# A change to a kernel

A Trainium2 kernel in raw Bass. Each change is traced through the code before it is run; then its result is given, and at the end why.

## The inputs

From the reference program:

~~~python
kernel_name = 'mk_adaln_d2_jaxref_r8_8f4403'
~~~

The reference program's inputs, by name, type and shape:

~~~text
L0_attn_x: float32 [2, 1024, 128]
L0_attn_w_qkv: float32 [384, 128]
L0_attn_w_proj: float32 [128, 128]
L0_attn_b_proj: float32 [128]
L0_attn_lambda_q1: float32 [4]
L0_attn_lambda_k1: float32 [4]
L0_attn_lambda_q2: float32 [4]
L0_attn_lambda_k2: float32 [4]
L0_attn_sub_norm_w: float32 [8]
L0_ffn_Wqkv: float32 [6, 128, 3072]
L0_ffn_q_scale: float32 [6, 64]
L0_ffn_k_scale: float32 [6, 64]
L0_ffn_Wo: float32 [6, 1024, 128]
L0_ffn_ln_g: float32 [6, 128]
L0_ffn_ln_b: float32 [6, 128]
L0_ffn_W1: float32 [6, 128, 682]
L0_ffn_b1: float32 [6, 682]
L0_ffn_W2: float32 [6, 341, 128]
L0_ffn_b2: float32 [6, 128]
L0_c: float32 [2, 128]
L0_wmod: float32 [128, 768]
L1_attn_Wq: float32 [128, 1024]
L1_attn_Wk: float32 [128, 1024]
L1_attn_Wv: float32 [128, 1024]
L1_attn_Wo: float32 [1024, 128]
L1_attn_bo: float32 [128]
L1_ffn_router_indices: int32 [256, 2]
L1_ffn_routing_weights: float32 [256, 8]
L1_ffn_gate_up_proj: float32 [8, 128, 256]
L1_ffn_gate_up_proj_bias: float32 [8, 256]
L1_ffn_down_proj: float32 [8, 128, 128]
L1_ffn_down_proj_bias: float32 [8, 128]
L1_c: float32 [2, 128]
L1_wmod: float32 [128, 768]
~~~

## The kernel

This version passes the check below. Parts that the changes do not touch are left out, as marked.

~~~python
from contextlib import ExitStack
import numpy as np
import concourse.bass as bass
from concourse import mybir
ALU = mybir.AluOpType
ACT = mybir.ActivationFunctionType
AX = mybir.AxisListType
F32 = mybir.dt.float32
BF16 = mybir.dt.bfloat16
I32 = mybir.dt.int32
ds = bass.ds
P = 128
D = 128
BATCHES, N = 2, 1024
# ... lines 15 to 18 left out
HEADS_B, DH, W = 16, 64, 32
INNER = HEADS_B * DH
# ... lines 21 to 24 left out
GROUP = 512
GROUPS = BATCHES * N // GROUP
# ... lines 27 to 35 left out
TERMS = 6
# ... lines 37 to 40 left out
HEADS_C = 16
FLOOR_C = 0.001
# ... lines 43 to 48 left out
def rotary_constants():
    half = np.arange(0, DH, 2, dtype=np.float32)
    inv_freq = (1.0 / np.float32(10000.0) ** (half / np.float32(DH))).astype(np.float32)
# ... lines 52 to 54 left out
    base = ((half + np.float32(0.4 * DH)) / np.float32(1.4 * DH)).astype(np.float32)
# ... lines 56 to 59 left out
    sin[:, :DH // 2] *= -1
    inv = np.float32(1.0) / scale
    table = np.stack([cos * scale, sin * scale, cos * inv, sin * inv]).astype(np.float32)
    return np.ascontiguousarray(table.reshape(4, TILES_PER_BATCH, P, DH).transpose(2, 0, 1, 3))
# ... lines 64 to 66 left out
    before = np.where(k >= a, 0.0, -1e30)
# ... lines 68 to 74 left out
def layer_norm(nc, tag, res, src, dst, scale, shift, groups, width, eps, update=None, staggered=False):
    mean_mat, ident = res["mean_mat"], res["ident"]
    chunks = width // P
    with nc.cleanup_on_exit(), ExitStack() as ctx:
        def sb(name, shape, dt=F32):
            return ctx.enter_context(nc.sbuf_tensor(tag + name, shape, dt))
# ... lines 81 to 102 left out
        def _(pe):
# ... lines 104 to 108 left out
            for n in range(len(groups)):
# ... lines 110 to 118 left out
                for c in range(chunks):
                    last_mm = pe.matmul(ps_spread[n % 2][:, P * c:P * c + P], inv_sd[n % 2][:, c:c + 1].to_broadcast([P, P]), ident[:], start=True, stop=True)
# ... lines 121 to 131 left out
        def _(dve):
            for n, (at, batch) in enumerate(groups):
                if update is None:
                    dve.sem_inc(updated, 1)
                else:
                    other, gain = update
                    dve.scalar_tensor_tensor(out=src[:, at:at + width], in0=other[:, at:at + width], scalar=gain[:, batch:batch + 1],
                                             in1=src[:, at:at + width], op0=ALU.mult, op1=ALU.add).then_inc(updated, 1)
# ... lines 140 to 146 left out
            for n, (at, batch) in enumerate(groups):
# ... lines 148 to 154 left out
                dve.tensor_tensor(normed[n % 2][:], centred[n % 2][:], ps_spread[n % 2][:, 0:width], ALU.mult).then_inc(normed_ready, 1)
                dve.wait_ge(normed_ready, n + 1)
                if staggered:
                    dve.tensor_scalar(dst[0:64, at:at + width], normed[n % 2][0:64], scale[0:64, batch:batch + 1], shift[0:64, batch:batch + 1],
                                      ALU.mult, ALU.add)
                    dve.tensor_scalar(dst[64:P, at + 1:at + 1 + width], normed[n % 2][64:P], scale[64:P, batch:batch + 1], shift[64:P, batch:batch + 1],
                                      ALU.mult, ALU.add).then_inc(done, 1)
                else:
                    dve.tensor_scalar(dst[:, at:at + width], normed[n % 2][:], scale[:, batch:batch + 1], shift[:, batch:batch + 1],
                                      ALU.mult, ALU.add).then_inc(done, 1)
STATE_GROUPS = [(group_column(n), n // 2) for n in range(GROUPS)]
def load_and_modulate(nc, res, x_in, consts_in, c_in, wmod_in):
    x, ident, mod = res["x"], res["ident"], res["mod"]
    with nc.cleanup_on_exit(), ExitStack() as ctx:
        def sb(name, shape, dt=F32):
            return ctx.enter_context(nc.sbuf_tensor("p_" + name, shape, dt))
# ... lines 171 to 195 left out
        def _(sp):
# ... lines 197 to 200 left out
            sp.dma_start(res["causal"][:], consts_in["causal"]).then_inc(consts_loaded, 16)
# ... lines 202 to 238 left out
        def _(dve):
# ... lines 240 to 252 left out
            dve.tensor_scalar(negative[:], gates, -1.0, None, ALU.mult).then_inc(steps, 1)
            dve.tensor_scalar(sign[:], gates, 0.0, 2.0, ALU.is_ge, ALU.mult).then_inc(steps, 1)
            dve.wait_ge(steps, 6)
            dve.tensor_scalar(mod[:, :, 1::3, :], raw[:, :, 1::3, :], 1.0, None, ALU.add).then_inc(steps, 1)
# ... lines 257 to 260 left out
            dve.scalar_tensor_tensor(out=mod[:, :, 2::3, :], in0=sign[:], scalar=-1.0, in1=size[:], op0=ALU.add, op1=ALU.mult).then_inc(steps, 1)
def project_maps(nc, res, h, ins):
    ident = res["ident"]
    terms_q, terms_k, v_aug = res["terms_q"], res["terms_k"], res["v_aug"]
    with nc.cleanup_on_exit(), ExitStack() as ctx:
        def sb(name, shape, dt=F32):
            return ctx.enter_context(nc.sbuf_tensor("q_" + name, shape, dt))
# ... lines 268 to 298 left out
        def _(sp):
            sp.dma_start(w_rows[:, 0:3, :], ins["L0_attn_w_qkv"].rearrange("(a p) n -> p a n", p=P)).then_inc(loaded, 16)
            sp.dma_start(w_rows[:, 3, :], ins["L0_attn_w_proj"]).then_inc(loaded, 16)
            for i, name in enumerate(("q1", "k1", "q2", "k2")):
                sp.dma_start(lam_in[:, i, :], ins["L0_attn_lambda_" + name].rearrange("(o n) -> o n", o=1).to_broadcast([P, HD_A])).then_inc(small_loaded, 16)
# ... lines 304 to 306 left out
            for i, (to, names) in enumerate(((terms_q, TERMS_Q), (terms_k, TERMS_K))):
                rows = to.rearrange("(b m) (d t) n -> t b (m d) n", b=BATCHES, t=TERMS)
# ... lines 309 to 311 left out
                for t, name in enumerate(names):
                    for b in range(BATCHES):
                        sp.dma_start(rows[t, b], split[name][i][:, b * N:b * N + N]).then_inc(terms_out, 16)
# ... lines 315 to 340 left out
        def _(act):
            for G in range(2 * GROUPS):
                i, n = divmod(G, GROUPS)
                cols = slice(GROUP * n, GROUP * n + GROUP)
                act.wait_ge(qk_ready, G + 1)
                act.activation(split["hi"][i][:, cols], ps_qk[G % 2][:], ACT.Copy).then_inc(hi_ready, 1)
                act.wait_ge(rest_ready, G + 1)
                act.activation(split["mid"][i][:, cols], rest[G % 2][:], ACT.Copy).then_inc(mid_ready, 1)
# ... lines 349 to 355 left out
        def _(dve):
            dve.wait_ge(w_turned, 1)
            dve.tensor_copy(w_t[:], ps_w[:, 0:3, :]).then_inc(w_held, 1)
            for G in range(2 * GROUPS):
                i, n = divmod(G, GROUPS)
                cols = slice(GROUP * n, GROUP * n + GROUP)
# ... lines 362 to 364 left out
                dve.tensor_tensor(rest[G % 2][:], ps_qk[G % 2][:], split["hi"][i][:, cols], ALU.subtract).then_inc(rest_ready, 1)
                dve.wait_ge(mid_ready, G + 1)
                dve.tensor_tensor(split["lo"][i][:, cols], rest[G % 2][:], split["mid"][i][:, cols], ALU.subtract).then_inc(lo_ready, 1)
            dve.wait_ge(small_loaded, 16 * (4 + HEADS_A + 1))
            dve.tensor_tensor(lam_products[:], lam_in[:, 0::2, :], lam_in[:, 1::2, :], ALU.mult).then_inc(lam_steps, 1)
            dve.wait_ge(lam_steps, 1)
            dve.tensor_reduce(lam_sums[:], lam_products[:], AX.X, ALU.add).then_inc(lam_steps, 1)
# ... lines 372 to 374 left out
            dve.tensor_scalar(res["minus_lam"][:], res["minus_lam"][:], -LAMBDA_INIT, None, ALU.add).then_inc(lam_steps, 1)
            dve.tensor_scalar(res["w_proj"][:], ps_w[:, 3, :], norm_w[:, 0:1], (1.0 - LAMBDA_INIT) * SHRINK, ALU.mult, ALU.mult).then_inc(lam_steps, 1)
            gate = res["mod"][:, 0, 2, :]
            dve.tensor_scalar(res["gated_bias"][:], gate, res["proj_bias"][:, 0:1], None, ALU.mult).then_inc(lam_steps, 1)
def join_maps(nc, res):
    x, joined, head_mean, ident = res["x"], res["joined"], res["head_mean"], res["ident"]
    with nc.cleanup_on_exit(), ExitStack() as ctx:
        def sb(name, shape, dt=F32):
            return ctx.enter_context(nc.sbuf_tensor("j_" + name, shape, dt))
# ... lines 384 to 426 left out
        def _(dve):
# ... lines 428 to 432 left out
            def join(n):
# ... lines 434 to 437 left out
                dve.tensor_tensor(mean[n % 2][:], joined[b][:, 0, :, lo:lo + GROUP], ps_inv[:], ALU.mult).then_inc(mean_ready, 1)
                dve.wait_ge(mean_ready, n + 1)
                dve.scalar_tensor_tensor(out=diff[n % 2][:], in0=mean[n % 2][:, 1], scalar=res["minus_lam"][:, 0:1], in1=mean[n % 2][:, 0],
                                         op0=ALU.mult, op1=ALU.add).then_inc(diff_ready, 1)
# ... lines 442 to 445 left out
            def keep(n):
# ... lines 447 to 451 left out
                dve.scalar_tensor_tensor(out=kept[n % 2][:], in0=ps_ms[:].unsqueeze(3).to_broadcast([P, CH, HEADS_A, VD_A]), scalar=OVERFLOW_A,
                                         in1=inv_rms[n % 2][:].unsqueeze(3).to_broadcast([P, CH, HEADS_A, VD_A]),
                                         op0=ALU.is_lt, op1=ALU.mult).then_inc(kept_ready, 1)
            def update(n):
                at = group_column(n)
                dve.wait_ge(gated_ready, n + 1)
                dve.tensor_tensor(x[:, at:at + GROUP], x[:, at:at + GROUP], gated[n % 2][:], ALU.add).then_inc(x_ready, 1)
            invert(0)
            for n in range(GROUPS):
# ... lines 461 to 467 left out
                dve.tensor_tensor(normed[n % 2][:], diff[n % 2][:], ps_kept[:], ALU.mult).then_inc(normed_ready, 1)
# ... lines 469 to 472 left out
        def _(act):
            def widen(n):
# ... lines 475 to 477 left out
                act.activation(inv_wide[n % 2][:].rearrange("p s c h e -> p (s c h) e"),
                               inv[n % 2][:].rearrange("p s c h -> p (s c h)").unsqueeze(2).to_broadcast([P, 2 * CH * HEADS_A, VD_A]), ACT.Copy).then_inc(inv_widened, 1)
# ... lines 480 to 537 left out
def attention_maps(nc, res):
    terms_q, terms_k, v_aug, joined, ident = res["terms_q"], res["terms_k"], res["v_aug"], res["joined"], res["ident"]
    ident_b = res["ident_b"]
    with nc.cleanup_on_exit(), ExitStack() as ctx:
        def sb(name, shape, dt=F32):
            return ctx.enter_context(nc.sbuf_tensor("a_" + name, shape, dt))
        def pb(name, shape, dt=F32):
            return ctx.enter_context(nc.psum_tensor("a_" + name, shape, dt))
# ... lines 546 to 564 left out
        ps_max = [pb(f"ps_max{i}", [P, N]) for i in range(2)]
        ps_scoresT = pb("ps_scoresT", [P, 3 * 512])
        ps_out = pb("ps_out", [P, 512])
# ... lines 568 to 598 left out
        def _(sp):
# ... lines 600 to 606 left out
            def rows(p):
# ... lines 608 to 626 left out
            rows(0)
            for p in range(PAIRS_A):
# ... lines 629 to 634 left out
                if p + 1 < PAIRS_A:
                    rows(p + 1)
# ... lines 637 to 758 left out
def local_blocks(nc, res, wts):
    y, z, ident, ident_b, mean_mat = res["y"], res["z"], res["ident"], res["ident_b"], res["mean_mat"]
    rope_base, band, inner_tile = res["rope_base"], res["band"], res["inner_tile"]
    PAIRS = HEADS_B // 2
    with nc.cleanup_on_exit(), ExitStack() as ctx:
        def sb(name, shape, dt=F32):
            return ctx.enter_context(nc.sbuf_tensor("b_" + name, shape, dt))
        def pb(name, shape, dt=F32):
            return ctx.enter_context(nc.psum_tensor("b_" + name, shape, dt))
# ... lines 768 to 770 left out
        w_o = sb("w_o", [P, PAIRS, D])
# ... lines 772 to 775 left out
        head_scale = sb("head_scale", [P, 4, DH])
        rope = sb("rope", [P, 2 * 4 * TILES_PER_BATCH, DH])
# ... lines 778 to 780 left out
        rot_q = sb("rot_q", [P, HEADS_B, DH])
        rot_k = sb("rot_k", [P, HEADS_B, DH])
        turned_q = sb("turned_q", [P, HEADS_B, DH])
        turned_k = sb("turned_k", [P, HEADS_B, DH])
# ... lines 785 to 789 left out
        qT = sb("qT", [P, PAIRS, P])
        kT = [sb(f"kT{i}", [P, PAIRS, 2, W + P]) for i in range(2)]
# ... lines 792 to 801 left out
        outT = sb("outT", [P, PAIRS, P])
# ... lines 803 to 810 left out
        psQ = pb("psQ", [P, INNER])
        psK = pb("psK", [P, INNER])
        psS = pb("psS", [P, INNER])
        psD = [pb(f"psD{i}", [P, 512]) for i in range(2)]
# ... lines 815 to 845 left out
        kT_held = sem("kT_held")
# ... lines 847 to 886 left out
        def stream(eng, step, middle=None, mlp=None):
# ... lines 888 to 914 left out
        def _(sp):
# ... lines 916 to 920 left out
            def load_scales(l):
                for i, name in ((0, "q_scale"), (2, "k_scale")):
                    row = wts[name][ds(l, 1)]
                    sp.dma_start(head_scale[:, i, :], row.to_broadcast([P, DH])).then_inc(scales_in, 16)
                    sp.dma_start(head_scale[:, i + 1, 0:DH // 2], row[:, DH // 2:DH].to_broadcast([P, DH // 2])).then_inc(scales_in, 16)
                    sp.dma_start(head_scale[:, i + 1, DH // 2:DH], row[:, 0:DH // 2].to_broadcast([P, DH // 2])).then_inc(scales_in, 16)
# ... lines 927 to 963 left out
        def _(pool):
            pool.memset(kT[0][:], 0.0).then_inc(zeroed, 1)
            pool.memset(kT[1][:], 0.0).then_inc(zeroed, 1)
# ... lines 967 to 978 left out
            def tables(l):
                pool.wait_ge(scales_in, 16 * 6 * (l + 1))
                for i in range(4):
                    pool.tensor_tensor(rope[:, ds(l % 2 * TABLES + i * T8, T8), :], rope_base[:, i],
                                       head_scale[:, i:i + 1, :].to_broadcast([P, T8, DH]), ALU.mult).then_inc(rope_ready, 1)
# ... lines 984 to 986 left out
            def step(l, b, s, par, lags, ahead=None):
                T = l * TILES + b * T8 + s
                def add(rot, turned, parts, added):
                    pool.wait_ge(parts, 2 * T + 2)
                    pool.tensor_tensor(turned[:], rot[:], turned[:], ALU.add).then_inc(added, 1)
                def unit(rot, turned, added, ready, used, lo):
# ... lines 993 to 995 left out
                    pool.tensor_tensor(rot[:], turned[:], inv_norm[:, lo:lo + HEADS_B].unsqueeze(2).to_broadcast([P, HEADS_B, DH]),
                                       ALU.mult).then_inc(ready, 1)
                if 2 in lags:
# ... lines 999 to 1007 left out
                    for j in (2, 3):
                        rows = slice(W * j, W * j + W)
                        pool.tensor_tensor(probsT[W * j - W:W * j, :, rows], packed[rows], ones[rows].unsqueeze(2).to_broadcast([W, HEADS_B, W]),
                                           ALU.mult).then_inc(high_back_ready, 1)
                        pool.wait_ge(high_back_ready, 2 * (T - 2) + j - 1)
                if 0 in lags:
# ... lines 1014 to 1019 left out
                    add(rot_q, turned_q, parts_q_ready, sum_q_ready)
                    tokens_of((b * T8 + s + 1) % TILES, 1 - par)
                    unit(rot_q, turned_q, sum_q_ready, unit_q_ready, qT_half, 0)
                if 1 in lags:
                    pool.wait_ge(inv_sum_ready, T)
                    for c in range(2):
                        pool.tensor_tensor(probs[:, :, c, :], probs[:, :, c, :],
                                           inv_sum[:].unsqueeze(2).to_broadcast([P, HEADS_B, W]), ALU.mult).then_inc(probs_ready, 1)
                if 0 in lags:
                    pool.wait_ge(parts_k_ready, 2 * T + 2)
                    for half in range(2):
                        heads = slice(8 * half, 8 * half + 8)
                        pool.tensor_tensor(turned_k[:, heads], rot_k[:, heads], turned_k[:, heads], ALU.add).then_inc(sum_k_ready, 1)
# ... lines 1033 to 1035 left out
                        pool.tensor_tensor(rot_k[:, heads], turned_k[:, heads],
                                           inv_norm[:, HEADS_B + 8 * half:HEADS_B + 8 * half + 8].unsqueeze(2).to_broadcast([P, 8, DH]),
                                           ALU.mult).then_inc(unit_k_ready, 1)
# ... lines 1039 to 1042 left out
        def _(act):
# ... lines 1044 to 1055 left out
            def step(l, b, s, par, lags, ahead=None):
                T = l * TILES + b * T8 + s
                if 1 in lags:
                    act.wait_ge(scores_ready, T - 1)
                    act.wait_ge(kT_held, 4 * (T - 1))
                    act.activation(kT[1 - par][:, :, :, 0:W].rearrange("p a s k -> p (a s) k"),
                                   kT[par][:, :, :, P:P + W].rearrange("p a s k -> p (a s) k"),
                                   ACT.Copy, scale=inner_tile[:, ds(tile_at(b, s, 1), 1)]).then_inc(kT_old, 1)
                    for half in range(2):
                        act.wait_ge(qT_half, 2 * (T - 1) + half + 1)
                        act.activation(qT[:, 4 * half:4 * half + 4, :].rearrange("p a b -> p (a b)"), psD[half][:], ACT.Copy).then_inc(qT_held, 1)
# ... lines 1067 to 1077 left out
                if 1 in lags:
                    for half in range(2):
                        act.wait_ge(kT_half, 2 * (T - 1) + half + 1)
                        for side in range(2):
                            rows = slice(64 * side, 64 * side + 64)
                            act.activation(kT[1 - par][rows, 4 * half:4 * half + 4, side, W:W + P],
                                           psD[half][rows, :].rearrange("p (a b) -> p a b", b=P), ACT.Copy).then_inc(kT_held, 1)
# ... lines 1085 to 1125 left out
        def _(pe):
# ... lines 1127 to 1138 left out
            def spread(l, b, n):
                pe.wait_ge(inv_sd_ready, l * GROUPS + 2 * b + n + 1)
                for c in range(GROUP // P):
                    last_mm = pe.matmul(ps_norm[n][:, P * c:P * c + P], inv_sd[:, c:c + 1].to_broadcast([P, P]), ident[:], start=True, stop=True)
                last_mm.then_inc(spread_ready, 1)
            def step(l, b, s, par, lags, ahead=None):
# ... lines 1145 to 1148 left out
                def turn(src, unit, parts, held, done):
                    for half in range(2):
# ... lines 1151 to 1153 left out
                        for pair in range(4 * half, 4 * half + 4):
                            last_mm = pe.transpose(psD[half][:, P * (pair % 4):P * (pair % 4) + P],
                                                   src[:, 2 * pair:2 * pair + 2, :].rearrange("p a b -> p (a b)"), ident[:])
# ... lines 1157 to 1177 left out
                if 1 in lags:
                    if 2 in lags:
                        pe.wait_ge(z_ready, T - 2)
                    for half in range(2):
                        pe.matmul(psS[:, 512 * half:512 * half + 512].rearrange("p (a b) -> p a b", b=2 * W), ident_b[:],
                                  band[:, ds(tile_at(b, s, 1), 1), :].to_broadcast([P, 8, 2 * W]), start=True, stop=False, skip_group_check=True)
                    pe.wait_ge(qT_held, 2 * T)
                    pe.wait_ge(kT_old, T)
                    for half in range(2):
                        pe.wait_ge(kT_held, 4 * (T - 1) + 2 * half + 2)
                        for pair in range(4 * half, 4 * half + 4):
                            for j in range(P // W):
                                last_mm = pe.matmul(psS[W * j:W * j + W, P * pair:P * pair + P].rearrange("p (a b) -> p a b", b=2 * W),
                                                    qT[:, pair, W * j:W * j + W],
                                                    kT[1 - par][:, pair, :, W * j:W * j + 2 * W],
                                                    start=False, stop=True, skip_group_check=True)
                    last_mm.then_inc(scores_ready, 1)
                if 2 in lags:
# ... lines 1196 to 1200 left out
                    if 1 in lags:
                        pe.wait_ge(kT_held, 4 * T)
                    else:
                        pe.wait_ge(outT_held, 2 * (T - 2))
                    for half in range(2):
                        for pair in range(4 * half, 4 * half + 4):
                            for side in range(2):
                                head = 2 * pair + side
                                rows = slice(64 * side, 64 * side + 64)
                                at = P * (pair % 4)
                                pe.matmul(psD[half][rows, at:at + P], v[par][:, DH * head:DH * head + DH], probsT[:, head, :],
                                          start=(pair % 4 == 0), stop=False, skip_group_check=True)
                        for pair in range(4 * half, 4 * half + 4):
                            for side in range(2):
                                head = 2 * pair + side
                                rows = slice(64 * side, 64 * side + 64)
                                at = P * (pair % 4)
                                last_mm = pe.matmul(psD[half][rows, at:at + W], v_edge[par][:, DH * head:DH * head + DH], edgeT[:, head, :],
# ... lines 1219 to 1225 left out
                if 0 in lags:
                    for half in range(2):
                        if 2 in lags:
                            pe.wait_ge(outT_held, 2 * (T - 2) + half + 1)
                        elif 1 in lags:
                            pe.wait_ge(kT_held, 4 * T)
# ... lines 1232 to 1235 left out
                if 2 in lags:
# ... lines 1237 to 1243 left out
                    for pair in range(PAIRS):
                        last_mm = pe.matmul(psS[:, 0:P], w_o[:, pair, :], outT[:, pair, :], start=(pair == 0), stop=(pair == PAIRS - 1))
# ... lines 1246 to 1282 left out
        def _(dve):
# ... lines 1284 to 1296 left out
            def scale(l, b, n):
# ... lines 1298 to 1300 left out
                dve.scalar_tensor_tensor(out=scaled[:], in0=centred[:], scalar=vecs[:, 0:1], in1=ps_norm[n], op0=ALU.mult, op1=ALU.mult).then_inc(scaled_ready, 1)
            def step(l, b, s, par, lags, ahead=None):
                T = l * TILES + b * T8 + s
                def rotary_cos(ps, rot, parts, halfT, tab):
                    dve.wait_ge(halfT, 2 * T)
                    dve.tensor_tensor(rot[:], ps[:].rearrange("p (h d) -> p h d", d=DH),
                                      rope[:, ds(l % 2 * TABLES + tab * T8 + s, 1), :].to_broadcast([P, HEADS_B, DH]), ALU.mult).then_inc(parts, 1)
                def rotary_sin(ps, turned, parts, tab):
                    swapped = ps[:].rearrange("p (h s d) -> p h s d", s=2, d=DH // 2)[:, :, ::-1, :]
                    table = rope[:, ds(l % 2 * TABLES + (tab + 1) * T8 + s, 1), :].to_broadcast([P, HEADS_B, DH]).rearrange("p h (s d) -> p h s d", s=2)
                    dve.tensor_tensor(turned[:].rearrange("p h (s d) -> p h s d", s=2), swapped, table, ALU.mult).then_inc(parts, 1)
                def squared_norm(squares, squared, lo):
                    dve.wait_ge(squared, T + 1)
                    dve.tensor_reduce(norm2[:, lo:lo + HEADS_B], squares[:].rearrange("p (h d) -> p h d", d=DH), AX.X, ALU.add).then_inc(norm2_ready, 1)
# ... lines 1315 to 1332 left out
                if 1 in lags:
# ... lines 1334 to 1336 left out
                    rows = probs[:].rearrange("p h c k -> p h (c k)")
                    dve.tensor_tensor(rows, scores, row_max[:].unsqueeze(2).to_broadcast([P, HEADS_B, 2 * W]), ALU.subtract).then_inc(shifted_ready, 1)
# ... lines 1339 to 1343 left out
                if 1 in lags:
                    dve.wait_ge(exp_ready, T)
                    dve.tensor_reduce(row_sum[:], rows, AX.X, ALU.add).then_inc(sum_ready, 1)
# ... lines 1347 to 1352 left out
                def add_projection():
                    dve.wait_ge(wo_ready, T - 1)
                    at = column(tile_at(b, s, 2))
                    dve.tensor_tensor(z[0:64, ds(at, P)], y[0:64, ds(at, P)], psS[0:64, 0:P], ALU.add)
                    dve.tensor_tensor(z[64:P, ds(at + 1, P)], y[64:P, ds(at + 1, P)], psS[64:P, 0:P], ALU.add).then_inc(z_ready, 1)
# ... lines 1358 to 1360 left out
                if 1 in lags:
# ... lines 1362 to 1368 left out
                    for j in range(P // W):
                        rows = slice(W * j, W * j + W)
                        dve.transpose(probsT[rows, :, rows], probs[rows, :, 1, :]).then_inc(probsT_ready, 1)
# ... lines 1372 to 1377 left out
            def mlp(l, b, begun, ended):
                for n in range(2):
# ... lines 1380 to 1383 left out
                    for c, (lo, size) in enumerate(CHUNKS):
                        dve.wait_ge(up_ready, 3 * G + c + 1)
                        dve.wait_ge(gelu_ready, 3 * G + c + 1)
                        dve.scalar_tensor_tensor(out=gated[0:size, c, :], in0=ps_up[c][0:size, :], scalar=bias_1[0:size, c:c + 1],
                                                 in1=gelu[0:size, c, :], op0=ALU.add, op1=ALU.mult).then_inc(gated_ready, 1)
                    if n == 0:
                        invert(l, b, 1)
                        scale(l, b, 1)
                    dve.wait_ge(mlp_ready, G + 1)
                    at = group_column(2 * b + n)
                    to = at if isinstance(l, int) and l == LAST else at + 1
                    dve.scalar_tensor_tensor(out=y[0:64, at:at + GROUP], in0=ps_y[n][0:64], scalar=vecs[0:64, 2:3], in1=z[0:64, at:at + GROUP],
                                             op0=ALU.add, op1=ALU.add)
                    dve.scalar_tensor_tensor(out=y[64:P, to:to + GROUP], in0=ps_y[n][64:P], scalar=vecs[64:P, 2:3], in1=z[64:P, at + 1:at + 1 + GROUP],
                                             op0=ALU.add, op1=ALU.add).then_inc(y_ready, 1)
            stream(dve, step, None, mlp)
def linear_attention(nc, res, h, wts, before):
    x, ident, causal, mod = res["x"], res["ident"], res["causal"], res["mod"]
    PAIRS = HEADS_C // 2
    AUG = DH + 1
    with nc.cleanup_on_exit(), ExitStack() as ctx:
        def sb(name, shape, dt=F32):
            return ctx.enter_context(nc.sbuf_tensor("c_" + name, shape, dt))
        def pb(name, shape, dt=F32):
            return ctx.enter_context(nc.psum_tensor("c_" + name, shape, dt))
        def sem(name):
            return nc.alloc_semaphore("c_" + name)
        w_q = sb("w_q", [P, INNER])
        w_k = sb("w_k", [P, INNER])
        w_v = sb("w_v", [P, INNER])
        w_o = sb("w_o", [P, PAIRS, D])
        bias_o = sb("bias_o", [P, 1])
# ... lines 1416 to 1422 stand in the diff
        inv = [sb(f"inv{i}", [P, 4]) for i in range(2)]
        attn = [sb(f"attn{i}", [P, HEADS_C, DH]) for i in range(2)]
        attnT = sb("attnT", [P, PAIRS, P])
        gated = sb("gated", [P, P])
        state = [sb(f"state{i}", [P, PAIRS, 2, AUG]) for i in range(2)]
        loaded = [sem(f"loaded{i}") for i in range(4)]
        bias_in = sem("bias_in")
        with nc.Block() as loads:
            @loads.sync
            def _(sp):
                for i, (to, name) in enumerate(((w_q, "L1_attn_Wq"), (w_k, "L1_attn_Wk"), (w_v, "L1_attn_Wv"))):
                    sp.dma_start(to[:], wts[name]).then_inc(loaded[i], 16)
                sp.dma_start(w_o[:], wts["L1_attn_Wo"].rearrange("(c p) n -> p c n", p=P)).then_inc(loaded[3], 16)
                sp.dma_start(bias_o[:], wts["L1_attn_bo"].rearrange("(p o) -> p o", o=1)).then_inc(bias_in, 16)
        before()
        ps_proj = [pb(f"ps_proj{i}", [P, 512]) for i in range(2)]
        ps_products = [pb(f"ps_products{i}", [P, 4, P]) for i in range(2)]
        ps_out = [pb(f"ps_out{i}", [P, 512]) for i in range(2)]
        ps_turn = pb("ps_turn", [P, 256])
        ps_wo = pb("ps_wo", [P, P])
        cleared = sem("cleared")
        ones_set = sem("ones_set")
        bias_ready = sem("bias_ready")
        hs_ready = sem("hs_ready")
        proj_ready = sem("proj_ready")
        q_held = sem("q_held")
        kT_held = sem("kT_held")
        k_held = sem("k_held")
        v_held = sem("v_held")
        products_ready = sem("products_ready")
        masked = sem("masked")
        out_ready = sem("out_ready")
        inv_ready = sem("inv_ready")
        attn_ready = sem("attn_ready")
        turned = sem("turned")
        attnT_held = sem("attnT_held")
        wo_ready = sem("wo_ready")
        gated_ready = sem("gated_ready")
        x_ready = sem("x_ready")
        state_ready = sem("state_ready")
        state_added = sem("state_added")
        def column(turn, par):
            return par * (N + 1) + 1 + turn * P
        def peeled(step):
            def run(eng):
                step(eng, 0, 0, (0,), False)
                step(eng, 0, 1, (0, 1), False)
                with eng.Fori(1, TILES // 2) as turn:
                    step(eng, turn, 0, (0, 1, 2), True)
                    step(eng, turn, 1, (0, 1, 2), True)
                step(eng, TILES // 2, 0, (1, 2), True)
                step(eng, TILES // 2, 1, (2,), True)
            return run
# ... lines 1476 to 1482 stand in the diff
            def step(eng, turn, par, lags, steady):
                g = 2 * turn + par
                if 2 in lags:
                    eng.wait_ge(gated_ready, g - 1)
                    at = column(turn - 1, par)
                    eng.tensor_tensor(x[:, ds(at, P)], x[:, ds(at, P)], gated[:], ALU.add).then_inc(x_ready, 1)
            peeled(step)(pool)
        @block.tensor
        def _(pe):
            def step(eng, turn, par, lags, steady):
                g = 2 * turn + par
                prev = 1 - par
                for j in range(4):
# ... lines 1496 to 1507 stand in the diff
                            eng.wait_ge(hs_ready, g + 1)
                        if not steady and par == 0:
# ... lines 1510 to 1516 stand in the diff
                                for i in range(4):
                                    lo = P * (4 * half + i)
                                    last_mm = eng.matmul(ps_proj[half][:, P * i:P * i + P], (w_q, w_k)[j][:, lo:lo + P], hs[par][:], start=True, stop=True)
                            else:
                                last_mm = eng.matmul(ps_proj[half][:], hs[par][:], (w_k, w_v)[j - 2][:, 512 * half:512 * half + 512], start=True, stop=True)
                            last_mm.then_inc(proj_ready, 1)
                    if 1 in lags:
                        if j == 0:
                            eng.wait_ge(v_held, 2 * g)
                            if steady:
                                eng.wait_ge(state_added, 4 * (g - 1))
                        eng.wait_ge(masked, 4 * (g - 1) + j + 1)
                        if steady or j >= 2:
                            eng.wait_ge(attn_ready, 4 * (g - 1) + j - 1)
                        for pair in (2 * j, 2 * j + 1):
                            lo = 2 * AUG * (pair % 2)
                            eng.matmul(ps_out[j % 2][:, lo:lo + 2 * AUG], qT[prev][:, pair, :],
                                       state[prev][:, pair].rearrange("p s e -> p (s e)"), start=True, stop=False, skip_group_check=True)
                            for side in range(2):
                                last_mm = eng.matmul(ps_out[j % 2][:, lo + AUG * side:lo + AUG * side + AUG], products[j % 2][:, 2 * (pair % 2) + side, :],
                                                     v[prev][:, 2 * pair + side, :], start=False, stop=True, skip_group_check=True)
                        last_mm.then_inc(out_ready, 1)
                    if 2 in lags:
                        eng.wait_ge(attn_ready, 4 * (g - 2) + j + 1)
                        if j > 0:
                            eng.wait_ge(attnT_held, 4 * (g - 2) + j)
                        for i in range(2):
                            last_mm = eng.transpose(ps_turn[:, P * i:P * i + P],
                                                    attn[par][:, 4 * j + 2 * i:4 * j + 2 * i + 2, :].rearrange("p a b -> p (a b)"), ident[:])
                        last_mm.then_inc(turned, 1)
                if 1 in lags:
                    if not steady:
                        eng.wait_ge(loaded[3], 16)
                    eng.wait_ge(k_held, 2 * g)
                    for half in range(2):
                        eng.wait_ge(attn_ready, 4 * (g - 1) + 3 + half)
                        for head in range(8):
                            pair, side = divmod(head, 2)
                            lo = DH * (8 * half + head)
                            last_mm = eng.matmul(ps_out[half][DH * side:DH * side + DH, AUG * pair:AUG * pair + AUG],
                                                 k[prev][:, lo:lo + DH], v[prev][:, 8 * half + head, :], start=True, stop=True)
                        last_mm.then_inc(state_ready, 1)
                if 2 in lags:
                    eng.wait_ge(attnT_held, 4 * (g - 1))
                    eng.wait_ge(gated_ready, g - 2)
# ... lines 1562 to 1568 stand in the diff
            act.wait_ge(ones_set, 2)
            def step(eng, turn, par, lags, steady):
                g = 2 * turn + par
                for j in range(4):
                    if 0 in lags and j == 3:
                        if steady:
                            eng.wait_ge(state_ready, 2 * (g - 1))
                        for half in range(2):
                            eng.wait_ge(proj_ready, 8 * g + 7 + half)
                            eng.activation(v[par][:, 8 * half:8 * half + 8, 0:DH], ps_proj[half][:].rearrange("p (h e) -> p h e", e=DH), ACT.Copy).then_inc(v_held, 1)
                    if 2 in lags:
                        eng.wait_ge(turned, 4 * (g - 2) + j + 1)
                        eng.wait_ge(wo_ready, g - 2)
                        eng.activation(attnT[:, 2 * j:2 * j + 2, :].rearrange("p a b -> p (a b)"), ps_turn[:], ACT.Copy).then_inc(attnT_held, 1)
                if 2 in lags:
                    eng.wait_ge(wo_ready, g - 1)
                    eng.wait_ge(x_ready, g - 2)
                    eng.activation(gated[:], ps_wo[:], ACT.Identity, scale=mod[:, 1, 2, par:par + 1], bias=gated_bias[:, par:par + 1]).then_inc(gated_ready, 1)
            act.wait_ge(bias_ready, 1)
            peeled(step)(act)
        @block.vector
# ... lines 1590 to 1596 stand in the diff
                eng.reciprocal(inv[j % 2][:], sums[:, :, DH]).then_inc(inv_ready, 1)
                eng.wait_ge(inv_ready, 4 * T + j + 1)
                eng.tensor_tensor(attn[par][:, 4 * j:4 * j + 4, :], sums[:, :, 0:DH],
                                  inv[j % 2][:].unsqueeze(2).to_broadcast([P, 4, DH]), ALU.mult).then_inc(attn_ready, 1)
            def step(eng, turn, par, lags, steady):
                g = 2 * turn + par
                prev = 1 - par
                T = g - 1
                if 0 in lags:
                    if steady:
                        eng.wait_ge(proj_ready, 8 * (g - 1))
                    eng.tensor_copy(hs[par][:], h[:, ds(column(turn, par), P)]).then_inc(hs_ready, 1)
                for j in range(4):
                    if 1 in lags:
                        eng.wait_ge(products_ready, 4 * T + j + 1)
                        if steady or j >= 2:
                            eng.wait_ge(out_ready, 4 * T + j - 1)
                        eng.tensor_tensor(products[j % 2][:], ps_products[j % 2][:], causal[:].unsqueeze(1).to_broadcast([P, 4, P]), ALU.mult).then_inc(masked, 1)
                        if j == 0 and steady:
                            eng.wait_ge(turned, 4 * (T - 1))
                        if j > 0:
                            normalise(eng, T, j - 1, prev)
                    if 0 in lags and j < 3:
                        if steady and j == 0:
                            eng.wait_ge(out_ready, 4 * (g - 1))
                        if steady and j == 1:
                            eng.wait_ge(products_ready, 4 * (g - 1))
                        if steady and j == 2:
                            eng.wait_ge(state_ready, 2 * (g - 1))
                        for half in range(2):
                            eng.wait_ge(proj_ready, 8 * g + 2 * j + half + 1)
                            cols = slice(4 * half, 4 * half + 4)
# ... lines 1629 to 1638 stand in the diff
                    normalise(eng, T, 3, prev)
                    for half in range(2):
                        eng.wait_ge(state_ready, 2 * T + half + 1)
                        for side in range(2):
                            rows = slice(DH * side, DH * side + DH)
                            to = state[prev][rows, 4 * half:4 * half + 4, side, :]
                            eng.tensor_tensor(to, to, ps_out[half][rows, 0:4 * AUG].rearrange("p (a e) -> p a e", e=AUG), ALU.add).then_inc(state_added, 1)
            peeled(step)(dve)
def experts(nc, res, h, wts, before):
    x, ident = res["x"], res["ident"]
    PARTS = ROUTED // P
    tokens = slice(1, 1 + ROUTED)
    with nc.cleanup_on_exit(), ExitStack() as ctx:
        def sb(name, shape, dt=F32):
            return ctx.enter_context(nc.sbuf_tensor("d_" + name, shape, dt))
        def pb(name, shape, dt=F32):
            return ctx.enter_context(nc.psum_tensor("d_" + name, shape, dt))
        def sem(name):
            return nc.alloc_semaphore("d_" + name)
        w_in = sb("w_in", [P, EXPERTS, 2 * INTER])
        w_out = sb("w_out", [P, EXPERTS, D])
        bias_rows = sb("bias_rows", [EXPERTS, 2 * INTER])
        bias_out = sb("bias_out", [EXPERTS, D])
        bias = sb("bias", [P, 2, EXPERTS])
        chosen_i = sb("chosen_i", [P, PARTS, TOP_K], I32)
        chosen = sb("chosen", [P, PARTS, TOP_K])
        router = sb("router", [P, PARTS, EXPERTS])
        numbers = sb("numbers", [P, EXPERTS])
        picked = sb("picked", [P, PARTS, TOP_K, EXPERTS])
        weight = sb("weight", [P, PARTS, EXPERTS])
        weightT = sb("weightT", [EXPERTS, ROUTED])
# ... lines 1670 to 1687 left out
        ps_gate = [pb(f"ps_gate{i}", [P, ROUTED]) for i in range(2)]
        ps_up = [pb(f"ps_up{i}", [P, ROUTED]) for i in range(2)]
        ps_weight = [pb(f"ps_weight{i}", [P, ROUTED]) for i in range(2)]
        ps_out = pb("ps_out", [P, ROUTED])
        ps_small = pb("ps_small", [P, 512])
# ... lines 1693 to 1711 left out
        def _(pool):
            for e in range(EXPERTS):
                pool.memset(numbers[:, e:e + 1], float(e)).then_inc(numbers_set, 1)
            for e in range(EXPERTS):
# ... lines 1716 to 1720 left out
                pool.tensor_tensor(inter[s][:], up1[s][:], weighted[s][:], ALU.mult).then_inc(inter_ready, 1)
        @block.tensor
        def _(pe):
# ... lines 1724 to 1727 left out
            def expert_in(e):
# ... lines 1729 to 1737 left out
                for c in range(PARTS):
                    last_mm = pe.matmul(ps_weight[s][:, P * c:P * c + P], weight[:, c, e:e + 1].to_broadcast([P, P]), ident[:], start=True, stop=True)
# ... lines 1740 to 1763 left out
        def _(dve):
# ... lines 1765 to 1769 left out
            for k in range(TOP_K):
                for c in range(PARTS):
                    dve.scalar_tensor_tensor(out=picked[:, c, k, :], in0=numbers[:], scalar=chosen[:, c, k:k + 1], in1=router[:, c, :],
                                             op0=ALU.is_equal, op1=ALU.mult).then_inc(router_steps, 1)
                    count += 1
            dve.wait_ge(router_steps, count)
            dve.tensor_tensor(weight[:], picked[:, :, 0, :], picked[:, :, 1, :], ALU.add).then_inc(router_steps, 3)
# ... lines 1777 to 1779 left out
            for e in range(EXPERTS):
# ... lines 1781 to 1784 left out
                dve.tensor_scalar(gate[s][:], ps_gate[s][:], bias[:, 0, e:e + 1], LIMIT, ALU.add, ALU.min).then_inc(gate_held, 1)
                dve.wait_ge(up_ready, e + 1)
                dve.tensor_scalar(up[s][:], ps_up[s][:], bias[:, 1, e:e + 1], LIMIT, ALU.add, ALU.min).then_inc(up_held, 1)
# ... lines 1788 to 1793 left out
                dve.tensor_scalar(up1[s][:], up[s][:], -LIMIT, 1.0, ALU.max, ALU.add).then_inc(up1_ready, 1)
                dve.wait_ge(silu_ready, e + 1)
                dve.wait_ge(spread_ready, e + 1)
                dve.scalar_tensor_tensor(out=weighted[s][:], in0=silu[s][:], scalar=1.0 / ALPHA, in1=ps_weight[s][:],
                                         op0=ALU.mult, op1=ALU.mult).then_inc(weighted_ready, 1)
            dve.wait_ge(out_ready, EXPERTS)
            dve.scalar_tensor_tensor(out=x[:, tokens], in0=ps_out[:], scalar=res["mod"][:, 1, 5, 0:1], in1=x[:, tokens],
                                     op0=ALU.mult, op1=ALU.add).then_inc(x_ready, 1)
def store(nc, res, out):
    x, ident = res["x"], res["ident"]
    with nc.cleanup_on_exit(), ExitStack() as ctx:
        rows = [ctx.enter_context(nc.sbuf_tensor(f"o_rows{n}", [P, 4, D], F32)) for n in range(GROUPS)]
        ps_rows = [ctx.enter_context(nc.psum_tensor(f"o_ps_rows{n}", [P, 4, D], F32)) for n in range(GROUPS)]
        turned = nc.alloc_semaphore("o_turned")
# ... lines 1808 to 1818 left out
        def _(dve):
            for n in range(GROUPS):
                dve.wait_ge(turned, n + 1)
                dve.tensor_copy(rows[n][:], ps_rows[n][:]).then_inc(held, 1)
        @block.sync
        def _(sp):
            for n in range(GROUPS):
                b, lo = n // 2, (n % 2) * GROUP
                sp.wait_ge(held, n + 1)
                sp.dma_start(out[b, lo:lo + GROUP, :].rearrange("(c p) d -> p c d", p=P), rows[n][:]).then_inc(sent, 16)
            sp.wait_ge(sent, 16 * GROUPS)
def build(nc, ins, consts, out):
    terms_q = nc.dram_tensor("terms_q", [MAPS, HD_A * TERMS, N], BF16).ap()
    terms_k = nc.dram_tensor("terms_k", [MAPS, HD_A * TERMS, N], BF16).ap()
    with ExitStack() as ctx:
        def sb(name, shape, dt=F32):
            return ctx.enter_context(nc.sbuf_tensor(name, shape, dt))
        res = {
# ... lines 1837 to 1840 left out
            "causal": sb("causal", [P, P]), "eps": sb("eps", [P, 1]),
            "rope_base": sb("rope_base", [P, 4, TILES_PER_BATCH, DH]), "band": sb("band", [P, TILES, 2 * W], BF16),
# ... lines 1843 to 1847 left out
        with ExitStack() as inner:
            def sb_a(name, shape, dt=F32):
                return inner.enter_context(nc.sbuf_tensor(name, shape, dt))
# ... lines 1851 to 1875 left out
def shape_constants():
    same = np.kron(np.eye(HEADS_A), np.ones((VD_A, VD_A)))
    return {
# ... lines 1879 to 1881 left out
        "causal": np.triu(np.ones((P, P), np.float32)),
# ... lines 1883 to 1899 left out
~~~

## The check

Each version is built for the chip and then run in the instruction-level simulator with its race detector on. The run must end, and the outputs must be finite and agree with the reference within bounds. A version can fail by a data race, a semaphore race, a deadlock, NaN or inf, wrong values, a read of memory that it has not written, or a refusal by the build. The simulator fills memory that was never written with NaN and refuses most reads of bytes that still belong to an earlier tile.

## Change 1, to the kernel above

~~~diff
--- before.py
+++ after.py
@@ -1416,7 +1416,7 @@
         gated_bias = sb("gated_bias", [P, BATCHES])
         hs = [sb(f"hs{i}", [P, P]) for i in range(2)]
         qT = [sb(f"qT{i}", [P, PAIRS, P]) for i in range(2)]
-        kT = [sb(f"kT{i}", [P, PAIRS, 2, P]) for i in range(2)]
+        kT = [sb(f"kT{i}", [P, PAIRS, P]) for i in range(2)]
         k = [sb(f"k{i}", [P, INNER]) for i in range(2)]
         v = [sb(f"v{i}", [P, HEADS_C, AUG]) for i in range(2)]
         products = [sb(f"products{i}", [P, 4, P]) for i in range(2)]
@@ -1476,7 +1476,7 @@
         block = ctx.enter_context(nc.Block())
         @block.gpsimd
         def _(pool):
-            for t in kT + state:
+            for t in state:
                 pool.memset(t[:], 0.0).then_inc(cleared, 1)
             for t in v:
                 pool.memset(t[:], 1.0).then_inc(ones_set, 1)
@@ -1496,12 +1496,13 @@
                     if 1 in lags:
                         if j == 0:
                             eng.wait_ge(q_held, 2 * g)
-                            eng.wait_ge(kT_held, 4 * g)
+                            eng.wait_ge(kT_held, 2 * g)
                         if steady or j >= 2:
                             eng.wait_ge(masked, 4 * (g - 1) + j - 1)
                         for i in range(4):
                             pair, side = 2 * j + i // 2, i % 2
-                            last_mm = eng.matmul(ps_products[j % 2][:, i, :], kT[prev][:, pair, side, :], qT[prev][:, pair, :], start=True, stop=True)
+                            rows = slice(DH * side, DH * side + DH)
+                            last_mm = eng.matmul(ps_products[j % 2][:, i, :], kT[prev][rows, pair, :], qT[prev][rows, pair, :], start=True, stop=True)
                         last_mm.then_inc(products_ready, 1)
                     if 0 in lags:
                         if j == 0:
@@ -1510,7 +1511,7 @@
                             eng.wait_ge(loaded[min(j, 1) if j < 3 else 2], 16)
                         for half in range(2):
                             before, count = ((v_held, 2 * g + half - 1), (q_held, 2 * g + half + 1),
-                                             (kT_held, 4 * g + 2 * half + 2), (k_held, 2 * g + half + 1))[j]
+                                             (kT_held, 2 * g + half + 1), (k_held, 2 * g + half + 1))[j]
                             if j > 0 or steady or par == 1:
                                 eng.wait_ge(before, count)
                             if j < 2:
@@ -1562,7 +1563,7 @@
                     for pair in range(PAIRS):
                         last_mm = eng.matmul(ps_wo[:], w_o[:, pair, :], attnT[:, pair, :], start=(pair == 0), stop=(pair == PAIRS - 1))
                     last_mm.then_inc(wo_ready, 1)
-            pe.wait_ge(cleared, 4)
+            pe.wait_ge(cleared, 2)
             peeled(step)(pe)
         @block.scalar
         def _(act):
@@ -1590,7 +1591,7 @@
         def _(dve):
             dve.wait_ge(bias_in, 16)
             dve.tensor_scalar(gated_bias[:], mod[:, 1, 2, :], bias_o[:, 0:1], None, ALU.mult).then_inc(bias_ready, 1)
-            dve.wait_ge(cleared, 4)
+            dve.wait_ge(cleared, 2)
             def normalise(eng, T, j, par):
                 eng.wait_ge(out_ready, 4 * T + j + 1)
                 sums = ps_out[j % 2][:, 0:4 * AUG].rearrange("p (h e) -> p h e", e=AUG)
@@ -1629,10 +1630,7 @@
                             if j == 0:
                                 eng.tensor_scalar(qT[par][:, cols, :].rearrange("p a b -> p (a b)"), ps_proj[half][:], 0.0, FLOOR_C, ALU.max, ALU.add).then_inc(q_held, 1)
                             elif j == 1:
-                                for side in range(2):
-                                    rows = slice(DH * side, DH * side + DH)
-                                    eng.tensor_scalar(kT[par][rows, cols, side, :], ps_proj[half][rows, :].rearrange("p (a b) -> p a b", b=P),
-                                                      0.0, FLOOR_C, ALU.max, ALU.add).then_inc(kT_held, 1)
+                                eng.tensor_scalar(kT[par][:, cols, :].rearrange("p a b -> p (a b)"), ps_proj[half][:], 0.0, FLOOR_C, ALU.max, ALU.add).then_inc(kT_held, 1)
                             else:
                                 eng.tensor_scalar(k[par][:, 512 * half:512 * half + 512], ps_proj[half][:], 0.0, FLOOR_C, ALU.max, ALU.add).then_inc(k_held, 1)
                 if 1 in lags:
~~~

### Trace

1. The diff in order, without judgement.
 - Line 1416: each `kT[i]` shrinks from `[P, PAIRS, 2, P]` to `[P, PAIRS, P]`.
 - Line 1476: the pool clears only the two `state` tiles, not `kT`; `cleared` ends lower.
 - Line 1496: the `kT_held` wait becomes `2 * g`. The products matmul reads `kT[prev][rows, pair, :]` and `qT[prev][rows, pair, :]` with `rows = slice(DH * side, DH * side + DH)`, into `ps_products[j % 2][:, i, :]`.
 - Line 1510: the `kT_held` entry of the projection waits becomes `2 * g + half + 1`.
 - Lines 1562 and 1590: `cleared` waits go from 4 to 2.
 - Line 1629: two half-partition writes of `kT` become one 128-partition write per half, with one increment.

2. `cleared`. The loop `for t in state` runs twice with one increment each, so the final value is 2. The tensor and vector queues both wait for 2, which means both memsets. No memset of `kT` is needed if every byte read was written by the vector engine; step 4 tests that. `ones_set` still gets 2 from `v`, matching `act.wait_ge(ones_set, 2)`.

3. `kT_held` counts. The vector engine increments once per half, so twice per g.
 - g = 0: values 1 and 2.
 - g = 1: 3 and 4.
 - g = 15 (turn 7, par 1): 31 and 32.
 The products at g read tile g-1. At g = 1 the wait is 2, both halves of tile 0. At g = 8 it is 16, tiles 0 to 7. At g = 16, the first epilogue step, it is 32, the final total.
 The projection wait at j = 3 guards `ps_proj[half]` after its drain by the `kT` write: g = 0 gives 1 and 2, and g = 15 gives 31 and 32. The projection at j = 3 for half 0 needs only the half 0 write, which comes first. There is no circle: the drain waits on `proj_ready` of 8g+5+half-2 (that is, `8 * g + 2 * j + half + 1` with j = 1, giving 8g+3 and 8g+4), posted by the j = 1 matmuls. The j = 2 matmuls are what reuse `ps_proj` next, and the index into the tuple at j = 2 selects `kT_held`. So the sentence naming j = 3 is wrong as to the index.

4. Correction to step 3: the `[j]` index makes `kT_held` the entry for j = 2, which overwrites `ps_proj[half]` after the j = 1 contents were drained. The counts 2g+half+1 are still the exact drain counts, and j = 3 uses `k_held`. Coverage: `kT[par][:, cols, :]` with `cols` 0:4 and 4:8 fills all eight pairs on all 128 partitions. The flattened output is 512 elements, equal to `ps_proj[half][:]`, and it has the same form as the `qT` write. No unwritten byte is read.

5. Reuse of `kT[par]`. At g the vector engine writes it at j = 1 after `eng.wait_ge(products_ready, 4 * (g - 1))`. The products of tile g-2 end at count 4(g-2)+4 = 4(g-1). At g = 2 that is 4, the products of tile 0. The overwrite is ordered after the reads.

6. Values. Formerly the other half of the partitions of `kT[:, pair, side, :]` was zero, so a 128-row contraction summed only the 64 rows of one head. Now the contraction runs over those 64 rows directly. Stationary `[64, 128]` and moving `[64, 128]` give `[128, 128]`, and `ps_products[j % 2][:, i, :]` is `[P, 128]`. Both operands start on the same partition, 0 or 64, which are legal tile starts. The arithmetic agrees with the previous version.

7. Placement in the array. Do the four matmuls of one j still execute one after another? For i = 0 and 2, `rows` is 0:64; for i = 1 and 3, it is 64:128. The Trainium skill on TensorE states that the row tile follows from where the operands start in SBUF, and that small-K matmuls in distinct row groups run concurrently, starting about 4 ns apart. Those start and end in program order, but order of ends does not prevent overlap. Before the change each matmul used all 128 rows, so no two occupied different row tiles.

8. The bank they write. `ps_products[j % 2]` is `[P, 4, P]` fp32: 4 × 128 × 4 = 2048 bytes per partition, one whole bank. Columns 0:128 belong to i = 0 and 128:256 to i = 1, in the same bank, and each writes all 128 partitions, so all four quadrants. The first occurrence is `step(eng, 0, 1, (0, 1), False)`, j = 0:
 - i = 0: `kT[0][0:64, 0, :]` into bank columns 0:128.
 - i = 1: `kT[0][64:128, 0, :]` into bank columns 128:256.
 Disjoint columns do not help. The Trainium skill's PSUM page says different row tiles cannot access one PSUM bank at the same time and that software must synchronise them; measured, such writes raise the collision error at four or more fp32 columns per matmul. Here each writes 128.

9. Is there a line that separates them? Inside `for i in range(4)` there are only the matmuls; the sole increment is `last_mm.then_inc(products_ready, 1)` after the loop, and no wait stands between i = 0 and i = 1. The same-engine queue order does not cover these two row tiles. The pattern repeats for every j from g = 1 to g = 16.

10. Could another printed place hold the same pattern harmlessly? The state products write `ps_out[half][DH * side:DH * side + DH, ...]` with full-row `k[prev]` and `v[prev]`: two column tiles on disjoint partitions, which the page allows in one bank. In `local_blocks`, `psS[W * j:W * j + W, ...]` likewise uses full rows and column tiles. These do not excuse the new pair. The neighbours after the products loop, the projections and `ps_out` matmuls, use 128 rows and other PSUM tensors.

11. Weighing. Counts, coverage, reuse and values all hold. What remains is the unordered pair of row-tile writes into a single bank, present on every trip and met first at g = 1, j = 0, i = 0 and 1. Nothing printed closes it. The forecast is a PSUM bank conflict reported as a race, with the reservation that the detector might treat TensorE writes as serial.

Verdict before the run: it fails with a data race (chance of passing: 17 in 100).

### Result

The version failed with a data race.

~~~text
PsumBankConflict: PSUM bank conflict (core 0): PE WRITE(c_ps_products0) and the earlier PE WRITE(c_ps_products0) both use PSUM bank 2, partitions 0-31, and nothing orders them: the earlier instruction is PE instruction #14125 and engine PE is only synchronized with PE instructions through #14122. PSUM collision: two Tensor Engine matmuls from different row tiles (stationary operands at SBUF partitions 0 and 64, tiling mode 64x128) write the same PSUM bank quadrant (partitions 0-127 and 0-127) without ordering. The PE array runs different row tiles of one tiling mode concurrently; on trn2 this is NRT error 1004 (PSUM_COLLISION) at 4 or more fp32 columns per matmul and silently wrong sums at 1-2 columns.
Prior Instruction I-20953 :  PE Matmult wait:S[c_kT_held]>=2 out=[dt.float32@c_ps_products0_set:[[512, 128], [1, 128]]] in=[dt.float32@c_qT0_set:[[1024, 64], [1, 128]], dt.float32@c_kT0_set:[[1024, 64], [1, 128]]] start_tensor_calc=True stop_tensor_calc=True tile_size=(64, 128) tile_position=(0, 0) 
Current Instruction I-20954 :  PE Matmult out=[dt.float32@c_ps_products0_set+128:[[512, 128], [1, 128]]] in=[dt.float32@c_qT0_set+65536:[[1024, 64], [1, 128]], dt.float32@c_kT0_set+65536:[[1024, 64], [1, 128]]] start_tensor_calc=True stop_tensor_calc=True tile_size=(64, 128) tile_position=(64, 0) 
~~~

## Trying a fix

Steps 7 to 9 found this fault. I-20953 and I-20954 are i = 0 and i = 1 at g = 1, j = 0: tile positions (0, 0) and (64, 0), both writing c_ps_products0 in bank 2. PE was synchronized only through #14122, before #14125.

~~~diff
--- before.py
+++ after.py
@@ -1450,4 +1450,5 @@
         k_held = sem("k_held")
         v_held = sem("v_held")
+        low_rows_done = sem("low_rows_done")
         products_ready = sem("products_ready")
         masked = sem("masked")
@@ -1500,8 +1501,12 @@
                         if steady or j >= 2:
                             eng.wait_ge(masked, 4 * (g - 1) + j - 1)
-                        for i in range(4):
+                        for i in (0, 2, 1, 3):
                             pair, side = 2 * j + i // 2, i % 2
                             rows = slice(DH * side, DH * side + DH)
+                            if i == 1:
+                                eng.wait_ge(low_rows_done, 4 * (g - 1) + j + 1)
                             last_mm = eng.matmul(ps_products[j % 2][:, i, :], kT[prev][rows, pair, :], qT[prev][rows, pair, :], start=True, stop=True)
+                            if i == 2:
+                                last_mm.then_inc(low_rows_done, 1)
                         last_mm.then_inc(products_ready, 1)
                     if 0 in lags:
~~~

The order 0, 2, 1, 3 leaves one row-tile switch per bank, and the wait closes it. Counts run from 1 at g = 1, j = 0 to 64 at g = 16, j = 3. Reuse of a bank, which switches back to the low rows, already waits on masked, behind products_ready. Each increment precedes its wait in the tensor queue, so no circle arises. The risks are the added semaphore and a fault in the code after this point that the first one hid. Chance of passing: 88 in 100.

The patched version passed the check.

The run confirms that one wait on `low_rows_done` per `j`, between `i` = 2 and `i` = 1, clears the conflict, and that no second fault stood behind it; the patched version was not run on a chip. The patch cures the fault and keeps the compact `kT`. It gives up the overlap of the two row tiles within each `j`. The order 0, 2, 1, 3 was not tested apart from the wait.

## Why change 1 failed

The deciding rule is on the Trainium skill's PSUM page and in the message: different row tiles may not write one bank at once, and software must order them. Before the change every products matmul used all 128 rows, with the unused half of `kT` zero; that protected these lines.

A chip would be harmed: the message gives error 1004 at four or more fp32 columns per matmul, and these write 128. This kernel on a chip: not run.

The trace in hindsight. The forecast was right, and by the real cause. Steps 7 to 9 decided it and hold.

Step 3 is false at "The projection wait at j = 3 guards `ps_proj[half]` after its drain by the `kT` write": the tuple's `kT_held` entry has index 2, so that is the j = 2 wait. "The projection at j = 3 for half 0 needs only the half 0 write" has the same wrong index. The end of step 3 and step 4 corrected it.

Recounted and sound: `cleared` 2, `kT_held` 2 at g = 1 and 32 at g = 16, drain waits 8g+3 and 8g+4, reuse bound 4(g-1). The result settles step 11's doubt that the detector might treat TensorE writes as serial, and the pass of the patched version bears out those counts. No deciding step rested on left-out lines.

To carry over. When a change slices a matmul's contraction to fewer partitions, here by dropping zero padding, check whether matmuls of one tiling mode land in different row tiles yet write a common quadrant of one PSUM bank, with nothing that makes the later one wait until the earlier one is complete; disjoint columns and queue order do not separate different row tiles of one tiling mode.
